# A change to a kernel

A Trainium2 kernel in raw Bass. Each change is traced through the code before it is run; then its result is given, and at the end why.

## The inputs

From the reference program:

~~~python
kernel_name = 'mk_gnn_ffn_d1_gnn_r8_95a2b8'
~~~

The reference program's inputs, by name, type and shape:

~~~text
x: float32 [12500, 256]
src: int32 [200000]
dst: int32 [200000]
edge_weight: float32 [200000]
L0_gnn_eps: float32 [1]
L0_gnn_W1: float32 [256, 256]
L0_gnn_b1: float32 [256]
L0_gnn_g1: float32 [256]
L0_gnn_be1: float32 [256]
L0_gnn_W2: float32 [256, 256]
L0_gnn_b2: float32 [256]
L0_gnn_g2: float32 [256]
L0_gnn_be2: float32 [256]
L0_ffn_W1: float32 [256, 1024]
L0_ffn_b1: float32 [1024]
L0_ffn_Wg: float32 [1024, 8]
L0_ffn_bg: float32 [8]
L0_ffn_Wd: float32 [8, 1024, 256]
L0_ffn_bd: float32 [8, 256]
~~~

## The kernel

This version passes the check below. Parts that the changes do not touch are left out, as marked.

~~~python
from contextlib import ExitStack
import concourse.bass as bass
from concourse import mybir
F32 = mybir.dt.float32
F32R = mybir.dt.float32r
F16 = mybir.dt.float16
BF16 = mybir.dt.bfloat16
I32 = mybir.dt.int32
ALU = mybir.AluOpType
ACT = mybir.ActivationFunctionType
AX = mybir.AxisListType
P = 128
N = 12500
E = 200000
D = 256
DH = D // P
HID = 1024
KC = HID // P
NE = 8
EPS = 1e-5
CH = 4
# ... lines 22 to 24 left out
LAST = NCH - 1
GT = 14
# ... lines 27 to 31 left out
NB = NBK + 1
# ... lines 33 to 35 left out
QJ = QS * RUN
VALS = 5
SORTED = VALS * QJ
BATCH = 28
# ... lines 40 to 50 left out
CX = 4
# ... lines 52 to 54 left out
CAP = -(-(N + 2 * (P - 1)) // 8) * 8
PAIRS_E = NE // 2
NOWHERE = PAIRS_E * CAP
STRAY = NOWHERE + P
REGION_ROWS = STRAY + CN
PAY_X = HID
PAY_GATE = HID + D
PAY_TOKEN = PAY_GATE + NE
PAY = PAY_TOKEN + 4
NO_TOKEN = 1 << 20
TTILES = N // P + NE
# ... lines 66 to 72 left out
        self.eng, self.sem = eng, sem
# ... lines 74 to 77 left out
    def link(self, ins):
        self.n += 1
        ins.then_inc(self.sem, 1)
        self.eng.wait_ge(self.sem, self.n)
# ... lines 82 to 85 left out
    def sb(self, name, shape, dt=F32):
        return self.ctx.enter_context(self.nc.sbuf_tensor(f"{self.phase}_{name}", shape, dt))
    def ps(self, name, shape, dt=F32):
        return self.ctx.enter_context(self.nc.psum_tensor(f"{self.phase}_{name}", shape, dt))
    def sem(self, name):
        return self.ctx.enter_context(self.nc.semaphore(f"{self.phase}_{name}"))
def later(i, by):
    return not isinstance(i, int) or i >= by
class Constants:
    def __init__(self, m):
        self.ident = m.sb("ident", [P, P])
        self.after = m.sb("after", [P, P], BF16)
# ... lines 98 to 103 left out
        self.steps = m.sem("steps")
        self.pe_turn = m.sem("pe_turn")
        self.act_turn = m.sem("act_turn")
        self.dve_turn = m.sem("dve_turn")
# ... lines 108 to 121 left out
        self.only = m.sb("only", [P, BATCH - 1 + P], BF16)
# ... lines 123 to 126 left out
        self.row = m.sb("row", [P, NG, GT, 2], BF16)
# ... lines 128 to 134 left out
def sort_edges(nc, c, k, x, src, dst, weight, gnn_eps, plain):
    with ExitStack() as ctx:
# ... lines 137 to 158 left out
        only = m.sb("only", [P, BATCH - 1 + P], I32)
        equal = m.sb("equal", [P, P])
        tiles = m.sb("tiles", [BATCH, T2, NB, 2])
        pairs = m.sb("pairs", [BATCH, T2, NB])
        upto = m.sb("upto", [BATCH, T2 + 1, NB])
        offset = m.sb("offset", [P, T2, NB, 2], F16)
        need_i = m.sb("need_i", [BATCH, NB], I32)
        need = m.sb("need", [BATCH, NB])
        base = m.sb("base", [BATCH, NB])
# ... lines 168 to 187 left out
        wide = counts.rearrange("p b f -> p (b f)").rearrange("p (g c) -> p g c", c=16)
# ... lines 189 to 200 left out
        iotas = m.sem("iotas")
# ... lines 202 to 228 left out
        act_turn = c.act_turn
        dve_turn = c.dve_turn
# ... lines 231 to 235 left out
        with nc.Block() as block:
# ... lines 237 to 277 left out
            def _(pool):
                pool.iota(ramp[:], [[1, P]], base=0, channel_multiplier=-1).then_inc(iotas, 1)
                pool.iota(line[:], [[1, P]], base=0, channel_multiplier=0).then_inc(iotas, 1)
                pool.iota(down[:], [[0, 1]], base=0, channel_multiplier=1).then_inc(iotas, 1)
                pool.iota(rev[:], [[-1, NE]], base=NE, channel_multiplier=0).then_inc(iotas, 1)
                pool.iota(of_bucket[:], [[1, NB], [0, 2]], base=0, channel_multiplier=0).then_inc(iotas, 1)
                pool.iota(of_run[:], [[1, RUNS]], base=0, channel_multiplier=0).then_inc(iotas, 1)
                pool.iota(run[:], [[P, QS]], base=0, channel_multiplier=1).then_inc(iotas, 1)
                pool.iota(only[:], [[1, BATCH - 1 + P]], base=1 - BATCH, channel_multiplier=0).then_inc(iotas, 1)
                pool.wait_ge(iotas, 8)
# ... lines 288 to 290 left out
                pool.iota(spread, [[1, BATCH], [0, P]], base=0, channel_multiplier=-1).then_inc(iotas, 1)
            @block.scalar
            def _(act):
                def keep_column(a):
                    act.wait_ge(col_done, a + 1)
                    for b in range(4):
                        tiles = min(4, GT - 4 * b)
# ... lines 298 to 305 left out
                def totals_of(i, s, before):
                    if later(i, 2):
                        act.wait_ge(stored[s], 16 * before)
                        act.sem_inc(act_turn, 1)
# ... lines 310 to 313 left out
                def turn(i, s, before):
# ... lines 315 to 320 left out
                    act.activation(std[:, s], squares[:, s], ACT.Sqrt, scale=1.0 / D, bias=eps[:, 0:1]).then_inc(std_ready, 1)
                    act.wait_ge(norm_ready, i + 1)
                    for j in range(CH):
                        ins = act.activation(xn[:, s, j, :], xt[:, s, j, :], ACT.Identity,
                                             scale=rstd[:, s, j, 0:1], bias=lift[:, s, j, 0:1])
# ... lines 326 to 343 left out
            def _(dve):
                steps = Steps(dve, steps_sem)
                dve.wait_ge(iotas, 8)
                dve.tensor_scalar(c.ident[:], ramp[:], 0.0, None, ALU.is_equal)
                dve.tensor_scalar(k.ident16[:], ramp[:], 0.0, None, ALU.is_equal).then_inc(consts, 1)
# ... lines 349 to 390 left out
                dve.wait_ge(iotas, 9)
# ... lines 392 to 394 left out
                def means(i, s):
# ... lines 396 to 400 left out
                    dve.tensor_scalar(mean[:, s], total_x[:, s], -1.0 / D, None, ALU.mult).then_inc(mean_ready, 1)
                def scales(i, s):
# ... lines 403 to 406 left out
                    dve.tensor_tensor(lift[:, s], mean[:, s], rstd[:, s], ALU.mult).then_inc(norm_ready, 1)
                def buckets(n):
                    if n >= BATCH:
                        dve.wait_ge(ranked, 2 * (n - BATCH + 1))
                    dve.tensor_tensor(hot[:, n % BATCH], k.bucket_pairs(n).unsqueeze(2).to_broadcast([P, T2, NB, 2]),
                                      k.of_bucket[:].unsqueeze(1).to_broadcast([P, T2, NB, 2]),
                                      ALU.is_equal).then_inc(hot_ready, 1)
# ... lines 414 to 418 left out
                def offsets(b):
# ... lines 420 to 436 left out
                    dve.tensor_tensor(offset[0:BATCH, :, :, 1], pairs[:], tiles[:, :, :, 0], ALU.add).then_inc(offset_ready, 1)
                def highest(n):
                    for h, (a0, a1) in enumerate(HALVES):
                        dve.wait_ge(ranked, 2 * n + h + 1)
                        dve.tensor_reduce(place[:, n % BATCH, 2 * a0:2 * a1].rearrange("p (a u) -> p a u", u=2),
                                          ranks[:, a0:a1, 0:2 * NB].rearrange("p a (b u) -> p a u b", u=2)[:, :, :, 0:NBK],
                                          AX.X, ALU.max).then_inc(reduced, 1)
# ... lines 444 to 455 left out
                def totals():
# ... lines 457 to 460 left out
                    dve.sem_inc(dve_turn, 1)
                    dve.tensor_copy(runsT[:], ranks[0:NG, 2, 0:NB]).then_inc(asked, 1)
                    dve.wait_ge(answered, 2)
                    dve.sem_inc(dve_turn, 1)
# ... lines 465 to 468 left out
                    dve.sem_inc(dve_turn, 1)
# ... lines 470 to 473 left out
                    dve.sem_inc(dve_turn, 1)
# ... lines 475 to 485 left out
                    dve.sem_inc(dve_turn, 1)
# ... lines 487 to 503 left out
                dve.sem_inc(dve_turn, 1)
# ... lines 505 to 589 left out
def send_messages(nc, c, k, plain, messages):
    SLOTS = 4
    with ExitStack() as ctx:
# ... lines 593 to 619 left out
        window_in = [m.sem(f"window_in{s}") for s in range(SLOTS)]
# ... lines 621 to 625 left out
        sent = [m.sem(f"sent{s}") for s in range(SLOTS)]
# ... lines 627 to 631 left out
        act_turn = c.act_turn
        dve_turn = c.dve_turn
# ... lines 634 to 646 left out
        with nc.Block() as block:
            @block.sync
            def _(sp):
                def group(i, s, turn):
                    base = sp.value_load(k.bases[0:1, ds(i, 1)], min_val=0, max_val=N - 1)
                    if later(i, SLOTS):
                        sp.wait_ge(rest_ready, i - SLOTS + 1)
                    sp.dma_start(window[:, s, :], plain[ds(base, P), :]).then_inc(window_in[s], 16)
                sp.wait_ge(zero_set, 1)
                end = sp.value_load(c.starts[0:1, NBK:NB], min_val=0, max_val=MAXRUNS * RUN)
                sp.dma_start(messages[ds(end, CROWS), :].rearrange("(p j) f -> p j f", p=P),
                             zeros[:].unsqueeze(1).to_broadcast([P, CJ, ROW])).then_inc(zero_out, 16)
# ... lines 659 to 661 left out
            def _(pool):
# ... lines 663 to 666 left out
                pool.wait_ge(pads_set, SLOTS)
                def group(i, s, turn):
                    pool.wait_ge(meta_ready, i + 1)
                    for q in range(QS):
# ... lines 671 to 676 left out
                        ).then_inc(sent[s], 16)
                all_groups(pool, group)
                for s in range(SLOTS):
                    pool.wait_ge(sent[s], 16 * QS * TURNS)
            @block.vector
            def _(dve):
# ... lines 683 to 685 left out
                def rows_of(i, d):
                    if later(i, 2):
                        dve.wait_ge(sorted_, i - 1)
                    wide = [P, GT, P // 2, 2]
                    dve.tensor_tensor(pairs(in_row[:, d]), k.row[:, ds(i, 1), :, :].rearrange("p o t u -> p (o t) u").unsqueeze(2).to_broadcast(wide),
                                      k.of_row[:].rearrange("p (m u) -> p m u", u=2).unsqueeze(1).to_broadcast(wide),
                                      ALU.is_equal).then_inc(in_row_ready, 1)
                def slots_of(i, d):
                    once = [P, GT, QJ // 2, 2]
                    wide = [P, GT, VALS, QJ // 2, 2]
# ... lines 696 to 702 left out
                    dve.tensor_tensor(
                        of_slot[:, d].rearrange("p t v (j u) -> p t v j u", u=2), pairs(in_slot[:]).unsqueeze(2).to_broadcast(wide),
                        k.vals[:, ds(i, 1), :, :, :].rearrange("p o t v u -> p (o t) v u").unsqueeze(3).to_broadcast(wide),
                        ALU.mult).then_inc(of_slot_ready, 1)
                def picks(i, q):
# ... lines 708 to 710 left out
                    dve.sem_inc(dve_turn, 1)
                    dve.tensor_scalar(pick[:, q * RUN:(q + 1) * RUN, :], ps_local[:, q % 2], k.down[:, 0:1], None,
                                      ALU.is_equal).then_inc(pick_ready, 1)
                def meta(i, s, d, turn):
                    dve.wait_ge(found_ready, i + 1)
                    if later(i, SLOTS):
                        dve.wait_ge(sent[s], 16 * QS * turn)
                    dve.sem_inc(dve_turn, 1)
# ... lines 719 to 822 left out
            def _(act):
                def keep(i, s, turn, q):
                    if q == 0 and later(i, SLOTS):
                        act.wait_ge(sent[s], 16 * QS * turn)
                    act.wait_ge(gathered, QS * i + q + 1)
                    act.activation(msg[:, s, q, :, 0:D], ps_msg[:, q % 2, :, :], ACT.Copy).then_inc(kept, 1)
                def take(i, d):
# ... lines 830 to 833 left out
                    act.activation(local[:, d, :], ps_found[:, 0:QJ], ACT.Copy).then_inc(local_ready, 1)
                    act.activation(found[:, d], ps_found[:, 0:SORTED].rearrange("p (v q) -> p v q", q=QJ), ACT.Copy).then_inc(found_ready, 1)
                def take_turned(i, d):
# ... lines 837 to 839 left out
                    act.activation(localT[0:QJ, d, :], ps_turned[0:QJ, 0:P], ACT.Copy).then_inc(localT_ready, 1)
                def high(i, s, turn):
# ... lines 842 to 844 left out
                    act.sem_inc(act_turn, 1)
                    act.activation(parts[:, s % 2, 0, :], window[:, s, :], ACT.Copy).then_inc(high_ready, 1)
# ... lines 847 to 864 left out
def collect(nc, c, src, dst, weight, plain, messages, hid):
    with ExitStack() as ctx:
# ... lines 867 to 902 left out
        act_turn = c.act_turn
        dve_turn = c.dve_turn
# ... lines 905 to 938 left out
        with nc.Block() as block:
# ... lines 940 to 968 left out
            def _(pool):
                general = pool.value_load(c.flag[0:1, 0:1], min_val=0, max_val=1)
                def slow_bucket(b, u, i):
                    def chunk(e, final):
                        pool.wait_ge(chunk_in, 64 if final else 48)
                        pool.sem_clear(chunk_in)
                        for t in range(GT):
                            pool.indirect_dma_start(
                                out=gathered[:, t, :], out_offset=None, in_=plain[:, :],
                                in_offset=bass.IndirectOffsetOnAxis(ap=dst_col[:, t:t + 1], axis=0),
# ... lines 979 to 987 left out
            def _(dve):
# ... lines 989 to 992 left out
                def finish(b, s, uses):
# ... lines 994 to 999 left out
                    dve.sem_inc(dve_turn, 1)
                    own_sum(dve, s, ps_sum[:, s, 0:D]).then_inc(sums_ready, 1)
                def bucket(b, u, i):
# ... lines 1003 to 1007 left out
                    for h, (j0, j1) in enumerate(HALVES):
# ... lines 1009 to 1011 left out
                        dve.sem_inc(dve_turn, 1)
                        if h == 0:
                            wide = [P, CX, P]
# ... lines 1015 to 1020 left out
                        if h == 0:
                            dve.wait_ge(high_ready, b + 1)
                            dve.sem_inc(dve_turn, 1)
# ... lines 1024 to 1106 left out
            def _(act):
                general = act.value_load(c.flag[0:1, 0:1], min_val=0, max_val=1)
                def bucket(b, u, i):
# ... lines 1110 to 1113 left out
                    act.sem_inc(act_turn, 1)
# ... lines 1115 to 1119 left out
                def keep(b, i, u):
                    act.wait_ge(turned, b + 1)
                    act.sem_inc(act_turn, 1)
                    act.activation(place(i, u), turned_sums(u % 2), ACT.Copy).then_inc(kept, 1)
                def slow_bucket(b, u, i):
                    act.wait_ge(bucket_turned, 1)
                    act.sem_clear(bucket_turned)
                    act.activation(place(i, u), turned_sums(0), ACT.Copy).then_inc(bucket_kept, 1)
# ... lines 1128 to 1132 left out
def linear(nc, c, w1, b1, g1, be1, w2, b2, g2, be2, hid, scale, shift):
    with ExitStack() as ctx:
        m = Memory(nc, ctx, "lin")
        hT = m.sb("hT", [P, 2, DH, CN])
        w_sb = m.sb("w_sb", [P, 2, DH, D])
# ... lines 1138 to 1152 left out
        act_turn = c.act_turn
        dve_turn = c.dve_turn
# ... lines 1155 to 1158 left out
        with nc.Block() as block:
            @block.sync
            def _(sp):
                for a, (w, vs) in enumerate(((w1, (b1, g1, be1)), (w2, (b2, g2, be2)))):
                    sp.dma_start(w_sb[:, a, :, :], w.rearrange("(k p) o -> p k o", p=P)).then_inc(params_in, 16)
# ... lines 1164 to 1167 left out
            def _(dve):
                steps = Steps(dve, steps_sem)
                def records(i, base):
                    dve.wait_ge(hid_ready, DH * (base + i + 1))
                    dve.sem_inc(dve_turn, 1)
# ... lines 1173 to 1176 left out
                def affine(a, sc, sh, base):
                    steps.restart()
                    records(LAST - 1, base)
                    steps.link(records(LAST, base))
# ... lines 1181 to 1186 left out
                    steps.link(dve.tensor_tensor(sc[:], tmp[:], vec[:, a, 1, :], ALU.mult))
                    steps.link(dve.tensor_tensor(tmp[:], mv[:, :, 0], sc[:], ALU.mult))
# ... lines 1189 to 1191 left out
                for a, (sc, sh) in enumerate(((sc1, sh1), (scale, shift))):
# ... lines 1193 to 1196 left out
            def _(pe):
                pe.wait_ge(params_in, 16 * 2 * (1 + 3 * DH))
                def layer1(i, s):
# ... lines 1200 to 1202 left out
                    for o in range(DH):
                        for h in range(DH):
                            ins = pe.matmul(ps_h[:, s, o, :], w_sb[:, 0, h, o * P:(o + 1) * P], columns(i, h),
                                            start=(h == 0), stop=(h == DH - 1))
                        ins.then_inc(hid_done, 1)
                def layer2(i, s):
                    pe.wait_ge(hT_ready, i + 1)
                    pe.wait_ge(hid_ready, DH * (NCH + i - 1))
                    for o in range(DH):
                        for h in range(DH):
                            ins = pe.matmul(ps_h[:, s, o, :], w_sb[:, 1, h, o * P:(o + 1) * P], hT[:, s, h, :],
# ... lines 1214 to 1226 left out
            def _(act):
                act.wait_ge(params_in, 16 * 2 * (1 + 3 * DH))
                def keep_first(i, s):
                    act.wait_ge(hid_done, DH * (i + 1))
                    act.sem_inc(act_turn, 1)
# ... lines 1232 to 1234 left out
                def keep_second(i, s):
                    for o in range(DH):
                        act.wait_ge(hid_done, DH * (NCH + i) + o + 1)
                        act.sem_inc(act_turn, 1)
                        act.activation(columns(i, o), ps_h[:, s, o, :], ACT.Identity,
                                       bias=vec[:, 1, 0, o:o + 1]).then_inc(hid_ready, 1)
                def norm(i, s):
                    act.wait_ge(hid_done, DH * (NCH + i - 1))
                    act.sem_inc(act_turn, 1)
                    for h in range(DH):
                        ins = act.activation(hT[:, s, h, :], columns(i, h), ACT.Relu,
                                             scale=sc1[:, h:h + 1], bias=sh1[:, h:h + 1])
# ... lines 1247 to 1257 left out
                with act.Fori(0, LAST // 2, 1) as i:
                    norm(2 * i + 1, 0)
                    keep_second(2 * i, 1)
                    norm(2 * i + 2, 1)
                    keep_second(2 * i + 1, 0)
# ... lines 1263 to 1269 stand in the diff
        w_hi = m.sb("w_hi", [P, DH, HID], F32R)
        w_lo = m.sb("w_lo", [P, DH, HID], F32R)
        wg_parts = m.sb("wg_parts", [P, KC, 2 * NE], F32R)
        xnT_hi = m.sb("xnT_hi", [P, 2, DH, CN], F32R)
# ... lines 1274 to 1285 left out
        pay = m.sb("pay", [P, 2, CH, PAY])
        w_in_pay = pay[:, 0].rearrange("p c f -> p (c f)")[:, 0:DH * HID].rearrange("p (k o) -> p k o", k=DH)
# ... lines 1288 to 1298 left out
        token = m.sb("token", [P, CH])
        token_i = m.sb("token_i", [P, CH], I32)
# ... lines 1301 to 1303 left out
        first_i = m.sb("first_i", [P, NE], I32)
        sign_i = m.sb("sign_i", [P, NE], I32)
        sign = m.sb("sign", [P, NE])
        place = m.sb("place", [P, CH, NE])
        where = m.sb("where", [P, CH])
        where_i = m.sb("where_i", [P, 2, CH], I32)
# ... lines 1310 to 1317 left out
        iotas = m.sem("iotas")
# ... lines 1319 to 1335 left out
        back_done = m.sem("back_done")
        back_ready = m.sem("back_ready")
        logit_done = m.sem("logit_done")
        chosen_ready = m.sem("chosen_ready")
# ... lines 1340 to 1346 stand in the diff
        steps_sem = c.steps
        PARAMS = 3 + KC
        def all_chunks(eng, chunk):
            chunk(0, 0, 0)
# ... lines 1351 to 1357 left out
        def later(i, by=1):
            return not isinstance(i, int) or i >= by
# ... lines 1360 to 1363 left out
        with nc.Block() as block:
            @block.sync
            def _(sp):
# ... lines 1367 to 1376 left out
                sp.dma_start(w_in_pay, w1.rearrange("(k p) o -> p k o", p=P)).then_inc(params_in, 16)
                sp.dma_start(wg_sb[:], wg.rearrange("(k p) o -> p k o", p=P)).then_inc(params_in, 16)
                sp.dma_start(bg_sb[:], bg.partition_broadcast(P)).then_inc(params_in, 16)
                for k in range(KC):
                    sp.dma_start(b_sb[:, k:k + 1], b1[k * P:(k + 1) * P].rearrange("(p o) -> p o", o=1)).then_inc(params_in, 16)
# ... lines 1382 to 1385 left out
                with sp.Fori(0, NE, 1) as e:
# ... lines 1387 to 1389 left out
                    sp.dma_start(expert_w[:, ds(e, 1), :, :].rearrange("p o k f -> p (o k) f"),
                                 wd.rearrange("e (k p) f -> p (e k) f", p=P)[:, ds(e * KC, KC), :]).then_inc(w_in, 16)
# ... lines 1392 to 1394 left out
            def _(pool):
                pool.iota(token_i[:], [[P, CH]], base=0, channel_multiplier=1).then_inc(iotas, 1)
                pool.iota(first_i[:], [[CAP, PAIRS_E], [CAP - 1, 2]], base=0, channel_multiplier=0).then_inc(iotas, 1)
                pool.iota(sign_i[:], [[0, PAIRS_E], [-2, 2]], base=1, channel_multiplier=0).then_inc(iotas, 1)
                def send(i, s):
                    pool.wait_ge(where_ready, i + 1)
                    pool.wait_ge(x2_copied, i + 1)
                    pool.wait_ge(back_ready, KC * (i + 1))
                    pool.sem_inc(pool_turn, 1)
                    for j in range(CH):
                        pool.indirect_dma_start(
                            out=regions[:, :],
                            out_offset=bass.IndirectOffsetOnAxis(ap=where_i[:, s, j:j + 1], axis=0),
                            in_=pay[:, s, j, :], in_offset=None,
                        ).then_inc(sent[s], 16)
                def chunk(i, s, before):
                    if later(i):
                        send(i - 1, 1 - s)
                    if later(i, 2):
                        pool.wait_ge(sent[s], 16 * CH * before)
                    pool.wait_ge(residual_ready, i + 1)
# ... lines 1416 to 1424 stand in the diff
                def second_output(i, k):
                    if k == 0 and later(i):
                        act.wait_ge(xn_turned, i)
                        act.sem_inc(act_turn, 1)
                    ins = act.activation(out2[:, k, :], hid[:, ds(i, 1), k, :].rearrange("p o n -> p (o n)"), ACT.Relu,
                                         scale=scale[:, k:k + 1], bias=shift[:, k:k + 1])
                    if k == DH - 1:
                        ins.then_inc(out2_ready, 1)
                def keep_xnT(i, s):
                    act.wait_ge(xn_turned, i + 1)
                    act.activation(xnT_hi[:, s], ps_x[:].rearrange("p c f -> p (c f)").rearrange("p (k n) -> p k n", k=DH),
                                   ACT.Copy).then_inc(xnT_hi_ready, 1)
                def keep_back(i, s, k, before):
                    if k == 0 and later(i, 2):
                        act.wait_ge(sent[s], 16 * CH * before)
                    act.wait_ge(back_done, KC * i + k + 1)
                    act.sem_inc(act_turn, 1)
                    act.activation(pay[:, s, :, k * P:(k + 1) * P], ps_b[:, k % 2, :, :], ACT.Copy).then_inc(back_ready, 1)
                def keep_logits(i):
                    act.wait_ge(logit_sum, i + 1)
                    if later(i):
                        act.wait_ge(logit_done, i)
                        act.sem_inc(act_turn, 1)
                    act.activation(gT[:], ps_g[0:2 * NE, :], ACT.Copy).then_inc(logit_kept, 1)
                def chunk(i, s, before):
                    for k in range(KC):
                        act.wait_ge(h_done, KC * i + k + 1)
                        act.sem_inc(act_turn, 1)
# ... lines 1453 to 1473 left out
            def _(dve):
# ... lines 1475 to 1478 left out
                steps.link(dve.tensor_copy(w_hi[:], w_in_pay))
                steps.link(dve.tensor_copy(wg_hi, wg_sb[:]))
                steps.link(dve.tensor_tensor(w_lo[:], w_in_pay, w_hi[:].bitcast(F32), ALU.subtract))
                steps.link(dve.tensor_tensor(wg_lo, wg_sb[:], wg_hi.bitcast(F32), ALU.subtract))
                dve.sem_inc(split, 1)
                dve.memset(pay[:, :, :, PAY_TOKEN:PAY], 0.0)
                dve.wait_ge(iotas, 3)
                steps.link(dve.tensor_copy(sign[:], sign_i[:]))
                steps.link(dve.tensor_copy(token[:], token_i[:]))
                steps.link(dve.tensor_scalar(stray[:], token[:], float(STRAY), None, ALU.add))
                steps.link(dve.tensor_copy(first[:], first_i[:]))
                wide = [P, CH, NE]
# ... lines 1491 to 1507 left out
                def guess():
                    steps.link(dve.tensor_scalar(v, mv[:, :, 1], EPS, None, ALU.add))
                    steps.link(dve.tensor_scalar(r.bitcast(I32), v.bitcast(I32), 1, None, ALU.arith_shift_right))
                    steps.link(dve.tensor_scalar(r.bitcast(I32), r.bitcast(I32), -1.0, ROOT_GUESS, ALU.mult, ALU.add))
                def closer():
                    steps.link(dve.scalar_tensor_tensor(half[:], r, -0.5, r, ALU.mult, ALU.mult))
# ... lines 1514 to 1522 left out
                def keep_xnT_rest(i, s):
                    dve.wait_ge(xnT_hi_ready, i + 1)
                    dve.sem_inc(dve_turn, 1)
                    dve.tensor_tensor(xnT_lo[:, s], ps_x[:].rearrange("p c f -> p (c f)").rearrange("p (k n) -> p k n", k=DH),
                                      xnT_hi[:, s].bitcast(F32), ALU.subtract).then_inc(xnT_ready, 1)
                def keep_rest(i, k):
                    dve.wait_ge(act_hi_ready, KC * i + k + 1)
                    dve.sem_inc(dve_turn, 1)
                    dve.tensor_tensor(act_lo[:, k % 2, :], act_h[:, k % 2, :], act_hi[:, k % 2, :].bitcast(F32),
                                      ALU.subtract).then_inc(act_lo_ready, 1)
                def choose(i, s):
# ... lines 1534 to 1546 left out
                    dve.tensor_tensor(chosen16[:], chosen[:], sign[:].unsqueeze(1).to_broadcast(wide), ALU.mult).then_inc(chosen_ready, 1)
# ... lines 1548 to 1599 left out
            def _(pe):
# ... lines 1601 to 1652 left out
                def chunk(i, s, before):
                    for k in range(KC):
# ... lines 1655 to 1658 left out
                        for q in range(DH):
# ... lines 1660 to 1663 left out
                            for w, a in ((w_hi, xnT_hi), (w_hi, xnT_lo), (w_lo, xnT_hi)):
                                ins = pe.matmul(ps_h[:, k % 2, :], w[:, q, k * P:(k + 1) * P], a[:, s, q, :],
                                                start=(q == 0 and w is w_hi and a is xnT_hi),
# ... lines 1667 to 1682 left out
                turn_back(0)
                turn_xn(0)
                all_chunks(pe, chunk)
                back(LAST, KC - 1)
                add_logits(LAST, KC - 2)
# ... lines 1688 to 1694 stand in the diff
        w_lo = m.sb("w_lo", [P, NE, KC, D], F32R)
        b_sb = m.sb("b_sb", [P, NE, D])
        w_hi = m.sb("w_hi", [P, NE, KC, D], F32R)
# ... lines 1698 to 1708 stand in the diff
        cum = m.sb("cum", [P, NE])
        sign_i = m.sb("sign_i", [P, NE], I32)
        sign = m.sb("sign", [P, NE])
        offset = m.sb("offset", [P, NE])
# ... lines 1713 to 1723 stand in the diff
        iotas = m.sem("iotas")
        none_set = m.sem("none_set")
        none_out = m.sem("none_out")
        table_ready = m.sem("table_ready")
        pay_in = [m.sem(f"pay_in{s}") for s in range(SLOTS)]
        turned = m.sem("turned")
        w_hi_ready = m.sem("w_hi_ready")
        part_ready = m.sem("part_ready")
        w_split = m.sem("w_split")
        hT_hi_ready = m.sem("hT_hi_ready")
        hT_ready = m.sem("hT_ready")
        total_ready = m.sem("total_ready")
        y_done = m.sem("y_done")
# ... lines 1737 to 1742 stand in the diff
        U = SLOTS
        FULL = TTILES // U
        def half_of(w, n):
            return w[:, n // 2, ds(n % 2 * (KC // 2), KC // 2), :].rearrange("p k f -> p (k f)")
        def part(n):
            return hT_hi[:, n % 2].rearrange("p k q -> p (k q)")
        def all_tiles(eng, tile):
            for u in range(U):
                tile(u, u, 0)
            with eng.Fori(1, FULL, 1) as i:
                for u in range(U):
                    tile(U * i + u, u, i)
            for u in range(TTILES - U * FULL):
                tile(U * FULL + u, u, FULL)
        def later(i, by):
            return not isinstance(i, int) or i >= by
        with nc.Block() as block:
            @block.sync
            def _(sp):
                sp.wait_ge(none_set, 1)
                for e in range(NE):
                    end = sp.value_load(ends[0:1, e:e + 1], min_val=0, max_val=NOWHERE - P)
                    sp.dma_start(regions[ds(end, P), :], none[:]).then_inc(none_out, 16)
                sp.dma_start(regions[NOWHERE:NOWHERE + P, :], none[:]).then_inc(none_out, 16)
# ... lines 1767 to 1772 stand in the diff
                        sp.sem_inc(sp_turn, 1)
                    at = sp.value_load(row_i[0:1, ds(i, 1)], min_val=0, max_val=NOWHERE)
                    sp.dma_start(pay[:, u % SLOTS, :], regions[ds(at, P), :]).then_inc(pay_in[u % SLOTS], 16)
                all_tiles(sp, tile)
# ... lines 1777 to 1784 stand in the diff
                    pool.indirect_dma_start(
                        out=out[:, :], out_offset=bass.IndirectOffsetOnAxis(ap=token[:, u % 2, :], axis=0),
                        in_=res[:, u % 2, :], in_offset=None, bounds_check=N - 1, oob_is_err=False,
                    ).then_inc(out_done[u % 2], 16)
                all_tiles(pool, tile)
                pool.wait_ge(out_done[0], 16 * ((TTILES + 1) // 2))
# ... lines 1791 to 1805 stand in the diff
                    if later(i, 2):
                        act.wait_ge(res_ready, i - 1)
                    act.activation(expd[:, s, :], pay[:, u % SLOTS, PAY_GATE:PAY_GATE + NE], ACT.Exp,
                                   accum_out=total[:, s, :]).then_inc(total_ready, 1)
                all_tiles(act, tile)
# ... lines 1811 to 1819 stand in the diff
                steps.link(dve.tensor_tensor(cum[:], cum[:], sign[:], ALU.mult))
                steps.link(dve.tensor_scalar(cum[:], cum[:], float(P - 1), None, ALU.add))
                steps.link(dve.tensor_copy(ntiles[:], cum[:]))
                steps.link(dve.tensor_scalar(ntiles[:], ntiles[:], 7, None, ALU.arith_shift_right))
                steps.link(dve.tensor_copy(ntiles_f[:], ntiles[:]))
                steps.link(dve.tensor_copy(cum[:], ntiles_f[:]))
                for e in range(1, NE):
                    steps.link(dve.tensor_tensor(cum[:, e:e + 1], cum[:, e:e + 1], cum[:, e - 1:e], ALU.add))
# ... lines 1828 to 1847 stand in the diff
                def keep_rest(i, s):
                    dve.wait_ge(hT_hi_ready, i + 1)
                    if later(i, 2):
                        dve.wait_ge(y_done, i - 1)
                    dve.sem_inc(dve_turn, 1)
                    dve.tensor_tensor(hT_lo[:, s], ps_t[:, s], hT_hi[:, s].bitcast(F32), ALU.subtract).then_inc(hT_ready, 1)
                def tile(i, u, turn):
                    s = u % 2
                    steps.restart()
                    if not isinstance(i, int) or i + 1 < TTILES:
# ... lines 1858 to 1862 left out
                    dve.sem_inc(dve_turn, 1)
                    steps.link(dve.tensor_tensor(res[:, s, :], ps_y[:, s, 0:D], b_sb[:, ds(e, 1), :].rearrange("p o f -> p (o f)"), ALU.add))
                    dve.tensor_copy(token[:, s, :], pay[:, u % SLOTS, PAY_TOKEN:PAY_TOKEN + 1])
                    dve.wait_ge(total_ready, i + 1)
                    dve.sem_inc(dve_turn, 1)
                    steps.link(dve.reciprocal(prob[:, s, :], total[:, s, :]))
                    dve.scalar_tensor_tensor(res[:, s, :], res[:, s, :], prob[:, s, :],
                                             pay[:, u % SLOTS, PAY_X:PAY_X + D], ALU.mult, ALU.add).then_inc(res_ready, 1)
                keep_rest(0, 0)
                all_tiles(dve, tile)
# ... lines 1873 to 1880 stand in the diff
                    if later(i, 2):
                        pe.wait_ge(hT_ready, i - 1)
                    for k in range(KC):
                        ins = pe.transpose(ps_t[:, s, k, :], pay[:, u % SLOTS, k * P:(k + 1) * P], c.ident[:])
                    ins.then_inc(turned, 1)
                def multiply(i, s):
                    e = pe.value_load(expert_i[0:1, ds(i, 1)], min_val=0, max_val=NE - 1)
                    pe.wait_ge(hT_ready, i + 1)
                    if later(i, 2):
                        pe.wait_ge(res_ready, i - 1)
                    for k in range(KC):
                        for h, w in ((hT_hi, w_hi), (hT_hi, w_lo), (hT_lo, w_hi)):
                            ins = pe.matmul(ps_y[:, s, 0:D], h[:, s, k, :], w[:, ds(e, 1), k, :].rearrange("p o f -> p (o f)"),
# ... lines 1894 to 1900 stand in the diff
                    for u in range(U):
                        turn_tile(U * i + u, u, i)
                        multiply(U * i + u - 1, (u - 1) % 2)
                for u in range(TTILES - U * FULL):
                    turn_tile(U * FULL + u, u, FULL)
                    multiply(U * FULL + u - 1, (u - 1) % 2)
                multiply(TTILES - 1, (TTILES - 1) % 2)
def gnn_ffn(nc, x, src, dst, edge_weight, gnn_eps, gnn_w1, gnn_b1, gnn_g1, gnn_be1, gnn_w2, gnn_b2, gnn_g2, gnn_be2,
            ffn_w1, ffn_b1, ffn_wg, ffn_bg, ffn_wd, ffn_bd, out):
    plain = nc.dram_tensor("node_rows", [NPAD, D], F32).ap()
    messages = nc.dram_tensor("messages", [(MAXRUNS + CAPR) * RUN, ROW], F32).ap()
    regions = nc.dram_tensor("regions", [REGION_ROWS, PAY], F32).ap()
    with ExitStack() as whole:
        m = Memory(nc, whole, "all")
        c = Constants(m)
# ... lines 1916 to 1921 stand in the diff
            send_messages(nc, c, k, plain, messages)
        with ExitStack() as ctx:
            nodes = Memory(nc, ctx, "nodes").sb("hid", [P, NCH, DH, CN])
            hid = nodes[:]
# ... lines 1926 to 1933 stand in the diff
def kernel(**inputs):
    import numpy as _np
    import concourse.bacc as _bacc
    from concourse.bass_utils import run_bass_kernel_spmd as _run
    nc = _bacc.Bacc("TRN2", target_bir_lowering=False, num_devices=1)
    arrays, args = {}, []
    for name in _INS:
        a = _np.ascontiguousarray(inputs[name])
        arrays[f"in_{name}_dram"] = a
        args.append(nc.dram_tensor(f"in_{name}_dram", a.shape, mybir.dt.from_np(a.dtype), kind="ExternalInput").ap())
# ... lines 1944 to 1946 left out
~~~

## The check

Each version is built for the chip and then run in the instruction-level simulator with its race detector on. The run must end, and the outputs must be finite and agree with the reference within bounds. A version can fail by a data race, a semaphore race, a deadlock, NaN or inf, wrong values, a read of memory that it has not written, or a refusal by the build. The simulator fills memory that was never written with NaN and refuses most reads of bytes that still belong to an earlier tile.

## Change 1, to the kernel above

~~~diff
--- before.py
+++ after.py
@@ -1263,7 +1263,7 @@
                 keep_second(LAST, 1)
                 act.wait_ge(var_ready, 2)
                 act.activation(std[:], tmp[:], ACT.Sqrt).then_inc(std_ready, 1)
-def gate(nc, c, x, w1, b1, wg, bg, wd, hid, expert_w, scale, shift, regions, ends):
+def gate(nc, c, x, w1, b1, wg, bg, wd, hid, expert_w, scale, shift, regions, ends, sent):
     with ExitStack() as ctx:
         m = Memory(nc, ctx, "gate")
         wg_sb = m.sb("wg_sb", [P, KC, NE])
@@ -1340,7 +1340,6 @@
         place_done = m.sem("place_done")
         where_ready = m.sem("where_ready")
         x2_copied = m.sem("x2_copied")
-        sent = [m.sem(f"sent{s}") for s in range(2)]
         act_turn = c.act_turn
         pool_turn = c.pool_turn
         dve_turn = c.dve_turn
@@ -1416,9 +1415,6 @@
                     pool.sem_inc(pool_turn, 1)
                     pool.tensor_copy(pay[:, s, :, PAY_X:PAY_X + D], x2[:, s]).then_inc(x2_copied, 1)
                 all_chunks(pool, chunk)
-                send(LAST, 0)
-                for s in range(2):
-                    pool.wait_ge(sent[s], 16 * CH * (LAST // 2 + 1 - s))
             @block.scalar
             def _(act):
                 act.wait_ge(params_in, 16 * PARAMS)
@@ -1688,7 +1684,8 @@
                 add_logits(LAST, KC - 1)
                 turn_logits(LAST)
                 count(LAST)
-def experts(nc, c, w_sb, bd, regions, ends, out):
+        return pay[:, 0], where_i[:, 0, :]
+def experts(nc, c, w_sb, bd, regions, ends, last_pay, last_where, sent, out):
     SLOTS = 6
     with ExitStack() as ctx:
         m = Memory(nc, ctx, "exp")
@@ -1698,11 +1695,14 @@
         none = m.sb("none", [P, PAY])
         tile_i = m.sb("tile_i", [P, TTILES], I32)
         tile_f = m.sb("tile_f", [P, TTILES])
-        past = m.sb("past", [P, TTILES])
         row = m.sb("row", [P, TTILES])
         expert = m.sb("expert", [P, TTILES])
         row_i = m.sb("row_i", [P, TTILES], I32)
         expert_i = m.sb("expert_i", [P, TTILES], I32)
+        index_i = m.sb("index_i", [P, NE], I32)
+        index = m.sb("index", [P, NE])
+        wide = m.sb("wide", [P, TTILES, NE])
+        past_wide = m.sb("past_wide", [P, TTILES, NE])
         first = m.sb("first", [P, NE], I32)
         ntiles = m.sb("ntiles", [P, NE], I32)
         ntiles_f = m.sb("ntiles_f", [P, NE])
@@ -1713,11 +1713,11 @@
         expd = m.sb("expd", [P, 2, NE])
         total = m.sb("total", [P, 2, 1])
         prob = m.sb("prob", [P, 2, 1])
-        pay = m.sb("pay", [P, SLOTS, PAY])
+        token = m.sb("token", [P, 2, 1], I32)
         hT_hi = m.sb("hT_hi", [P, 2, KC, P], F32R)
         hT_lo = m.sb("hT_lo", [P, 2, KC, P], F32R)
         res = m.sb("res", [P, 2, D])
-        token = m.sb("token", [P, 2, 1], I32)
+        pay = m.sb("pay", [P, SLOTS, PAY])
         ps_t = m.ps("ps_t", [P, 2, KC, P])
         ps_y = m.ps("ps_y", [P, 2, 512])
         w_in = m.sem("w_in")
@@ -1737,6 +1737,7 @@
         res_ready = m.sem("res_ready")
         out_done = [m.sem(f"out_done{s}") for s in range(2)]
         pool_turn = c.pool_turn
+        act_turn = c.act_turn
         dve_turn = c.dve_turn
         sp_turn = c.sp_turn
         steps_sem = c.steps
@@ -1767,6 +1768,8 @@
                 sp.dma_start(b_sb[:].rearrange("p e f -> p (e f)"), bd.rearrange("e f -> (e f)").partition_broadcast(P)).then_inc(w_in, 16)
                 sp.wait_ge(none_out, 16 * (NE + 1))
                 sp.wait_ge(table_ready, 1)
+                for s in range(2):
+                    sp.wait_ge(sent[s], 16 * CH * (LAST // 2 + 1 - s))
                 def tile(i, u, turn):
                     if later(i, SLOTS):
                         sp.wait_ge(res_ready, i - SLOTS + 1)
@@ -1777,8 +1780,17 @@
             @block.gpsimd
             def _(pool):
                 pool.iota(tile_i[:], [[1, TTILES]], base=0, channel_multiplier=0).then_inc(iotas, 1)
+                pool.iota(index_i[:], [[1, NE]], base=0, channel_multiplier=0).then_inc(iotas, 1)
                 pool.iota(first[:], [[CAP, PAIRS_E], [CAP - P, 2]], base=0, channel_multiplier=0).then_inc(iotas, 1)
                 pool.iota(sign_i[:], [[0, PAIRS_E], [-2, 2]], base=1, channel_multiplier=0).then_inc(iotas, 1)
+                for j in range(CH):
+                    pool.indirect_dma_start(
+                        out=regions[:, :],
+                        out_offset=bass.IndirectOffsetOnAxis(ap=last_where[:, j:j + 1], axis=0),
+                        in_=last_pay[:, j, :], in_offset=None,
+                    ).then_inc(sent[0], 16)
+                for e in range(NE):
+                    pool.tensor_copy(w_hi[:, e], w_sb[:, e]).then_inc(w_hi_ready, 1)
                 def tile(i, u, turn):
                     pool.wait_ge(res_ready, i + 1)
                     pool.sem_inc(pool_turn, 1)
@@ -1791,15 +1803,17 @@
                 pool.wait_ge(out_done[1], 16 * (TTILES // 2))
             @block.scalar
             def _(act):
-                for e in range(NE):
-                    act.activation(w_hi[:, e], w_sb[:, e], ACT.Copy).then_inc(w_hi_ready, 1)
                 for n in range(2 * NE):
                     if n >= 2:
                         act.wait_ge(w_split, n - 1)
                     act.activation(part(n), half_of(w_sb, n), ACT.Copy).then_inc(part_ready, 1)
                 def tile(i, u, turn):
                     s = u % 2
+                    if not later(i, 2):
+                        act.wait_ge(w_split, 2 * NE - 1 + i)
                     act.wait_ge(turned, i + 1)
+                    if not later(i, 2):
+                        act.sem_inc(act_turn, 1)
                     if later(i, 2):
                         act.wait_ge(y_done, i - 1)
                     act.activation(hT_hi[:, s], ps_t[:, s], ACT.Copy).then_inc(hT_hi_ready, 1)
@@ -1811,9 +1825,14 @@
             @block.vector
             def _(dve):
                 steps = Steps(dve, steps_sem)
+                shape = [P, TTILES, NE]
+                def across(tiles):
+                    return tiles[:].unsqueeze(2).to_broadcast(shape)
+                def along(numbers):
+                    return numbers[:].unsqueeze(1).to_broadcast(shape)
                 steps.link(dve.memset(none[:], 0.0))
                 dve.memset(none[:, PAY_TOKEN:PAY_TOKEN + 1], float(NO_TOKEN)).then_inc(none_set, 1)
-                dve.wait_ge(iotas, 3)
+                dve.wait_ge(iotas, 4)
                 steps.link(dve.tensor_copy(sign[:], sign_i[:]))
                 steps.link(dve.tensor_copy(tile_f[:], tile_i[:]))
                 steps.link(dve.tensor_tensor(cum[:], ends[:], first[:], ALU.subtract))
@@ -1828,20 +1847,22 @@
                 steps.link(dve.tensor_tensor(offset[:], ntiles_f[:], cum[:], ALU.subtract))
                 steps.link(dve.tensor_tensor(offset[:], offset[:], sign[:], ALU.mult))
                 steps.link(dve.scalar_tensor_tensor(offset[:], offset[:], float(P), first[:], ALU.mult, ALU.add))
-                steps.link(dve.memset(expert[:], 0.0))
-                for e in range(NE):
-                    steps.link(dve.scalar_tensor_tensor(expert[:], tile_f[:], cum[:, e:e + 1], expert[:], ALU.is_ge, ALU.add))
-                steps.link(dve.tensor_scalar(row[:], expert[:], float(NE), float(NOWHERE), ALU.is_equal, ALU.mult))
-                for e in range(NE):
-                    way = float(P) if e % 2 == 0 else float(-P)
-                    steps.link(dve.tensor_scalar(past[:], tile_f[:], way, offset[:, e:e + 1], ALU.mult, ALU.add))
-                    steps.link(dve.scalar_tensor_tensor(past[:], expert[:], float(e), past[:], ALU.is_equal, ALU.mult))
-                    steps.link(dve.tensor_tensor(row[:], row[:], past[:], ALU.add))
-                steps.link(dve.tensor_copy(row_i[:], row[:]))
+                steps.link(dve.tensor_copy(index[:], index_i[:]))
+                steps.link(dve.tensor_tensor(wide[:], across(tile_f), along(cum), ALU.is_ge))
+                steps.link(dve.tensor_reduce(expert[:], wide[:], AX.X, ALU.add))
+                steps.link(dve.scalar_tensor_tensor(past_wide[:], across(tile_f), float(P), along(sign), ALU.mult, ALU.mult))
+                steps.link(dve.tensor_tensor(past_wide[:], past_wide[:], along(offset), ALU.add))
+                steps.link(dve.tensor_tensor(wide[:], across(expert), along(index), ALU.is_equal))
+                steps.link(dve.tensor_tensor(wide[:], wide[:], past_wide[:], ALU.mult))
+                steps.link(dve.tensor_reduce(row[:], wide[:], AX.X, ALU.add))
+                steps.link(dve.tensor_scalar(tile_f[:], expert[:], float(NE), float(NOWHERE), ALU.is_equal, ALU.mult))
+                steps.link(dve.tensor_tensor(row_i[:], row[:], tile_f[:], ALU.add))
                 steps.link(dve.tensor_scalar(expert_i[:], expert[:], float(NE - 1), None, ALU.min))
                 dve.sem_inc(table_ready, 1)
                 for n in range(2 * NE):
+                    dve.wait_ge(w_hi_ready, n // 2 + 1)
                     dve.wait_ge(part_ready, n + 1)
+                    dve.sem_inc(dve_turn, 1)
                     dve.tensor_tensor(half_of(w_lo, n), half_of(w_sb, n), part(n).bitcast(F32), ALU.subtract).then_inc(w_split, 1)
                 dve.wait_ge(w_in, 16)
                 dve.sem_inc(dve_turn, 1)
@@ -1873,8 +1894,6 @@
             @block.tensor
             def _(pe):
                 pe.wait_ge(table_ready, 1)
-                pe.wait_ge(w_hi_ready, NE)
-                pe.wait_ge(w_split, 2 * NE)
                 def turn_tile(i, u, turn):
                     s = u % 2
                     pe.wait_ge(pay_in[u % SLOTS], 16 * (turn + 1))
@@ -1894,7 +1913,11 @@
                                             start=(k == 0 and h is hT_hi and w is w_hi), stop=(k == KC - 1 and h is hT_lo))
                     ins.then_inc(y_done, 1)
                 turn_tile(0, 0, 0)
-                for u in range(1, U):
+                turn_tile(1, 1, 0)
+                pe.wait_ge(w_hi_ready, NE)
+                pe.wait_ge(w_split, 2 * NE)
+                multiply(0, 0)
+                for u in range(2, U):
                     turn_tile(u, u, 0)
                     multiply(u - 1, (u - 1) % 2)
                 with pe.Fori(1, FULL, 1) as i:
@@ -1916,6 +1939,7 @@
         ends = m.sb("ends", [P, NE], I32)
         scale = m.sb("scale", [P, DH])
         shift = m.sb("shift", [P, DH])
+        sent = [m.sem(f"sent{s}") for s in range(2)]
         with ExitStack() as ctx:
             k = Edges(Memory(nc, ctx, "edges"))
             sort_edges(nc, c, k, x, src, dst, edge_weight, gnn_eps, plain)
@@ -1926,8 +1950,8 @@
             expert_w = hid.rearrange("p c h n -> p (c h n)")[:, 0:NE * KC * D].rearrange("p (e k f) -> p e k f", e=NE, k=KC)
             collect(nc, c, src, dst, edge_weight, plain, messages, hid)
             linear(nc, c, gnn_w1, gnn_b1, gnn_g1, gnn_be1, gnn_w2, gnn_b2, gnn_g2, gnn_be2, hid, scale, shift)
-            gate(nc, c, x, ffn_w1, ffn_b1, ffn_wg, ffn_bg, ffn_wd, hid, expert_w, scale, shift, regions, ends)
-        experts(nc, c, expert_w, ffn_bd, regions, ends, out)
+            last_pay, last_where = gate(nc, c, x, ffn_w1, ffn_b1, ffn_wg, ffn_bg, ffn_wd, hid, expert_w, scale, shift, regions, ends, sent)
+        experts(nc, c, expert_w, ffn_bd, regions, ends, last_pay, last_where, sent, out)
 _INS = ['x', 'src', 'dst', 'edge_weight', 'L0_gnn_eps', 'L0_gnn_W1', 'L0_gnn_b1', 'L0_gnn_g1', 'L0_gnn_be1',
         'L0_gnn_W2', 'L0_gnn_b2', 'L0_gnn_g2', 'L0_gnn_be2', 'L0_ffn_W1', 'L0_ffn_b1', 'L0_ffn_Wg', 'L0_ffn_bg',
         'L0_ffn_Wd', 'L0_ffn_bd']
~~~

### Trace

1. The hunks, in order.
- `gate` takes `sent` as a parameter, drops its own pair, drops `send(LAST, 0)` and the two final waits, and returns `pay[:, 0]` and `where_i[:, 0, :]`.
- `experts` drops `past`, adds `index_i`, `index`, `wide`, `past_wide`, and moves `pay` behind `token`, `hT_*` and `res`.
- SP in `experts` waits for both `sent` before its pay loads.
- Pool adds one iota, four scatters and eight `w_hi` copies; ACT loses the copies and gains `w_split` waits.
- DVE builds the tile table in wide form and waits on `w_hi_ready` per split.
- PE transposes tiles 0 and 1 before its weight waits.
- `gnn_ffn` owns `sent` and passes the views on.

2. Counts of `sent`. CN looks like CH*P = 512, so NCH = 25, LAST = 24. Chunks 0, 2, .., 24 use slot 0, 13 in all: 13*4*16 = 832. Chunks 1, .., 23 use slot 1, 12 in all: 768. The SP waits are 16*4*(12+1-s): 832 and 768. Inside `gate`, chunk i issues send(i-1), so chunk 24 issues send 23; send 24 comes from `experts` on `sent[0]`. Before chunk 24, `pool.wait_ge(sent[s], 16 * CH * before)` asks 12*64 = 768 on slot 0, so send 22 has landed before send 24 starts. No two sends share a semaphore in flight.

3. Does the last scatter see complete data? It lost the waits on `where_ready`, `x2_copied`, `back_ready`. The producers (DVE, Pool, ACT) sit in the gate's Block, the scatter in the next. The phases hand over `hid` across Blocks with no printed semaphore, so the Block end must order engine work. That is the builder's behaviour, not printed; DMAs in flight are covered by `sent`.

4. Which new buffers lie on the freed `last_pay`? Offsets are per partition from the start of `hid`, assuming stack allocation. `hid` is 25*2*512*4 = 102400 bytes. In `experts`: `w_lo` 0 to 65536 (exactly over `w_sb`, hence the in-place split), `b_sb` to 73728, `w_hi` to 139264, `none` 5168 to 144432, six tables of 420 to 146952, the wide pair 6720 to 153672, small ones to about 154100, `hT_hi` to about 162300, `hT_lo` to about 170500, `res` to about 172500, `pay` 31008 to about 203550.
The gate starts at 102400: `wg_sb` 256, `w_hi` and `w_lo` 16384, `wg_parts` 512, `xnT_hi` 8192 reach 127744; then lines 1274 to 1285 are left out. Names used later include `xnT_lo` (8192), `act_h`, `act_hi`, `act_lo` (4096 each by their use), `out2` (4096), `x2` and an x/xn buffer (likely 8192 each). If all stand before `pay`, it starts near 168700. The exact place is not printed.

5. Who writes early? Before the scatter is done, writes can reach `none`, the tables, `w_hi` and `hT_hi` (through `part(n)`): everything below about 162300. `hT_lo` is written after `turned`, which needs `pay_in`, which SP issues only after both `sent` waits. `res`, `token` and `pay` hang on the same chain. So `last_pay` is safe if it starts at or above about 162300, which the likely sum gives with some 6 KB to spare. Moving `pay` to the end puts only gated buffers there. `where_i` is allocated after the gate's `pay`, whose 41344 bytes then end beyond 203550, so nothing in `experts` covers it. Slot 1 of send 23, possibly still in flight, lies higher than slot 0 and is covered by `sent[1]`.

6. Space. Growth is 6720 + 64 - 420 = 6364 bytes. The end near 203550 plus the constants has to stay within about 208 KiB, 212992. `ident` 512 and `after` 256 are printed, the other constants are not; about 9 KB remain for them. The gate, which passed, reaches about 210000 by step 4, so small constants are implied.

7. Do the scatter and SP's `none` writes meet in DRAM? SP writes `regions[ds(end, P)]` with no `sent` wait. Even experts fill upward and `end` is the row after the last token; odd ones fill downward from the top, and `first` = CAP-P in `experts` fits an `end` at the start of the 128 rows below. CAP = 12760 leaves at least 260 rows between the two sides, and two pads need 256. Padding tokens go to STRAY and up, past NOWHERE+P. The byte sets are disjoint. A detector that took `out=regions[:, :]` as the whole tensor would object; the gate already leaves four such scatters in flight together, though on one queue, so this does not settle it fully.

8. Weight split. Pool copies `w_hi[:, e]` from `w_sb[:, e]`; DVE overwrites half n after `dve.wait_ge(w_hi_ready, n // 2 + 1)`. For n=0 and 1 that is 1, e=0; for n=15 it is 8. All reads precede the in-place write, and ACT's read is covered by `part_ready`. The copy is SBUF to SBUF, legal for GpSimd. `w_hi` and the subtracted `part` come from different engines; both are F32R conversions of the same values, so a rounding difference would be at most tiny.

9. `hT_hi` reuse. Part n=14 sits in slot 0; tile 0 waits `w_split` >= 15, so split 14 has read it. Tile 1 waits 16, covering n=15 in slot 1. Tiles 2 and up come later on the in-order ACT queue. Closed.

10. PE order: turn 0, turn 1, waits, multiply 0, turn 2, multiply 1, and so on. Earlier it was turn 0, turn 1, multiply 0: the same sequence. `turn_tile(2)` waits `hT_ready` >= 1, from `keep_rest(0, 0)` after the splits. Each `ps_t` slot is 4096 bytes, two banks of its own, so transposing tile 1 while tile 0 is read hits other banks. Cycle check: splits need Pool and ACT parts only; SP's first six loads need `table_ready` and `sent`; neither waits for PE. Pool's tile waits follow its copies. No cycle.

11. Table. `wide` = tile >= cum, summed: the old count. `past_wide` = tile*128*sign + offset, with sign +1 for even and -1 for odd, equals the old `way`. The mask `index` = `expert` picks one term; expert 8 matches none, giving 0 + 51040. `tile_f` is overwritten after its last read, each step linked. `row_i` takes integers below 2^24. The fourth iota matches `dve.wait_ge(iotas, 4)`; `index_i` is converted before use.

12. Weighing. No certain fault appears. The riskiest access is the scatter's read of `last_pay` in freed memory, closed by `sp.wait_ge(sent[s], ...)` for all buffers above `hT_hi`; the rest depends on the unprinted gate layout. Next is the overlap of scatter and `none` writes in DRAM. Both would show as a data race. The forecast is a pass.

Verdict before the run: it passes the check (chance of passing: 80 in 100).

### Result

The version passed the check. It also gave the right result on a Trainium2 chip.

## Why change 1 passed

A near version failed with a data race:

~~~text
RaceCondition: Single-core race (core 0)
WRITE(exp_hT_hi) without proper synchronization with prior op READ(exp_hT_hi) which is DVE instruction #5344, but this WRITE is only synchronized with DVE instructions through #5343.
Prior Instruction I-13621 : DVE TensorTensor out=[dt.float32r@exp_w_lo_set+14336:[[16384, 128], [1, 1024]]] in=[dt.float32@nodes_hid_set+14336:[[25600, 128], [1, 1024]], dt.float32@exp_hT_hi_set:[[2048, 128], [1, 1024]]] op=AluOpType.subtract  update:S[exp_w_split]++1
[cut]
~~~

From that version to this one:

~~~diff
--- before.py
+++ after.py
@@ -1738,4 +1738,5 @@
         out_done = [m.sem(f"out_done{s}") for s in range(2)]
         pool_turn = c.pool_turn
+        act_turn = c.act_turn
         dve_turn = c.dve_turn
         sp_turn = c.sp_turn
@@ -1809,5 +1810,9 @@
                 def tile(i, u, turn):
                     s = u % 2
+                    if not later(i, 2):
+                        act.wait_ge(w_split, 2 * NE - 1 + i)
                     act.wait_ge(turned, i + 1)
+                    if not later(i, 2):
+                        act.sem_inc(act_turn, 1)
                     if later(i, 2):
                         act.wait_ge(y_done, i - 1)
~~~

The easiest place to break is the double use of `hT_hi`. `part(n)` borrows slot `n % 2` for the weight split, and ACT then overwrites the same slot with tile 0 or 1. PE now issues `turn_tile(0, 0, 0)` and `turn_tile(1, 1, 0)` before `pe.wait_ge(w_split, 2 * NE)`, so `turned` no longer implies that the splits are finished.

ACT's own last split wait, at n = 15, is only `w_split` >= 14, which covers splits 0 to 13. The added `act.wait_ge(w_split, 2 * NE - 1 + i)` asks 15 before tile 0 and 16 before tile 1, so splits 14 and 15 have read slots 0 and 1.

The near version lacks that wait. Its message names DVE's subtract into `exp_w_lo_set+14336`, which is 7*2048, the first half of expert 7, so n = 14, reading `exp_hT_hi_set` at slot 0. The later write is synchronized only through DVE #5343, not #5344. The message does not name the writer; it is likely ACT's copy of `ps_t` for tile 0. The rule comes from code and message together: a slot may be rewritten by another engine only after a wait, a drain or a barrier that covers its last reader. In the kernel before the change, PE's wait for all 16 splits ahead of any transpose gave this.

The trace in hindsight. The forecast was right. Step 9 decided it: part 14 in slot 0 against 15, part 15 in slot 1 against 16. The near version's message names the first of these, part 14 in slot 0. Step 12 ranked the scatter's read of `last_pay` as riskiest instead, and did not name the `hT_hi` wait.

Steps 4 to 6 rested on left-out gate buffers and constants, and step 3 on the Block end ordering engines. The pass shows that the build fits and that the race detector objects neither to the freed `last_pay` nor to the scatters beside the `none` writes. It does not prove the guessed address near 168700. The correct result on the chip is one run, not proof of every schedule.

To carry over. When a consumer's wait is moved later so that its first work starts sooner, check each scratch slot that the old wait also protected: a next writer on another engine still needs a wait, direct or through another engine, a drain or a barrier that covers the slot's last reader, counted for the final uses.
